# A change to a kernel

A Trainium2 kernel in raw Bass. Each change is traced through the code before it is run; then its result is given, and at the end why.

## The inputs

From the reference program:

~~~python
kernel_name = 'mk_dlrm_tower_d1_rec_r8_e1b013'
~~~

The reference program's inputs, by name, type and shape:

~~~text
r_dense_features: float32 [2048, 128]
ids: int32 [2048, 26]
tbl_0: float32 [125000, 128]
tbl_1: float32 [1000, 128]
tbl_2: float32 [12500, 128]
tbl_3: float32 [1250, 128]
tbl_4: float32 [1000, 128]
tbl_5: float32 [1000, 128]
tbl_6: float32 [12500, 128]
tbl_7: float32 [1250, 128]
tbl_8: float32 [1000, 128]
tbl_9: float32 [1250, 128]
tbl_10: float32 [1000, 128]
tbl_11: float32 [12500, 128]
tbl_12: float32 [12500, 128]
tbl_13: float32 [12500, 128]
tbl_14: float32 [1000, 128]
tbl_15: float32 [1000, 128]
tbl_16: float32 [12500, 128]
tbl_17: float32 [1000, 128]
tbl_18: float32 [12500, 128]
tbl_19: float32 [1000, 128]
tbl_20: float32 [1000, 128]
tbl_21: float32 [1250, 128]
tbl_22: float32 [1250, 128]
tbl_23: float32 [1250, 128]
tbl_24: float32 [12500, 128]
tbl_25: float32 [1250, 128]
W_top1: float32 [607, 512]
b_top1: float32 [512]
W_top2: float32 [512, 256]
b_top2: float32 [256]
W_top3: float32 [256, 1]
~~~

## The kernel

This version passes the check below.

~~~python
import concourse.bass as bass
from concourse import mybir
from contextlib import ExitStack
NUM_TABLES = 26
FEATURES = NUM_TABLES + 1
DIM = 128
P = 128
BATCH = 2048
CHUNK = 256
CHUNKS = BATCH // CHUNK
TILES_PER_CHUNK = CHUNK // P
HIDDEN1, HIDDEN2 = 512, 256
ROWS = [125000, 1000, 12500, 1250, 1000, 1000, 12500, 1250, 1000, 1250, 1000, 12500, 12500, 12500,
        1000, 1000, 12500, 1000, 12500, 1000, 1000, 1250, 1250, 1250, 12500, 1250]
PICKED = [1, 4, 5, 8, 10, 14]
GATHERED = [f for f in range(NUM_TABLES) if f not in PICKED]
PICK_ROWS = 1000
PICK_PARTS = 125
PICK_PER_PART = PICK_ROWS // PICK_PARTS
ONEHOTS = (len(PICKED) + 1) // 2
HALVES = [range(ONEHOTS), range(ONEHOTS, len(PICKED))]
AHEAD = 2
ORDER = [0] + [1 + f for f in GATHERED] + [1 + f for f in PICKED]
MOVED = 1 + len(GATHERED)
POSITIONS = 32
GROUP = 4
GROUPS = [list(range(a, min(a + GROUP, MOVED))) for a in range(0, MOVED, GROUP)]
BLOCKS = 4
SLOTS = 7
SECONDS = FEATURES - 1
QUADS = 8
GRAM_GROUPS = P // (BLOCKS * QUADS)
L1_BLOCKS, L2_BLOCKS = HIDDEN1 // P, HIDDEN2 // P
def slots_of(j):
    return min(SLOTS, SECONDS - SLOTS * j)
def build(nc, dense, ids, ids_rows, tables, w_pairs, w_dense, b1, w2, b2, w3, identity, row_ids, out):
    fp32, fp32r, i32 = mybir.dt.float32, mybir.dt.float32r, mybir.dt.int32
    ALU = mybir.AluOpType
    ACT = mybir.ActivationFunctionType
    N = len(PICKED)
    NG = len(GROUPS)
    assert NG % 2 == 0, "each bank of transposes serves every second group"
    HALF = NG // 2
    ctx = ExitStack()
    with ctx:
        def sb(name, shape, dt):
            return ctx.enter_context(nc.sbuf_tensor(name, shape, dt))
        def sem(name):
            return ctx.enter_context(nc.semaphore(name))
        idx = sb("idx", [P, 2, NUM_TABLES], i32)
        rows = sb("rows", [P, 2, MOVED, DIM], fp32)
        xt = sb("xt", [P, 2, P, POSITIONS], fp32)
        pairs = sb("pairs", [P, SLOTS, P], fp32)
        pairs_high = sb("pairs_high", [P, SLOTS, CHUNK], fp32r)
        pairs_low = sb("pairs_low", [P, SLOTS, CHUNK], fp32r)
        dense_high = sb("dense_high", [P, CHUNK], fp32r)
        dense_low = sb("dense_low", [P, CHUNK], fp32r)
        hidden = sb("hidden", [P, 4, CHUNK], fp32)
        h1, h2 = hidden[:, 0:2, :], hidden[:, 2:4, :]
        h1_high = sb("h1_high", [P, L1_BLOCKS, CHUNK], fp32r)
        h1_low = sb("h1_low", [P, L1_BLOCKS, CHUNK], fp32r)
        wp_high = sb("wp_high", [P, L1_BLOCKS, SLOTS, P], fp32r)
        wp_low = sb("wp_low", [P, L1_BLOCKS, SLOTS, P], fp32r)
        wd_high = sb("wd_high", [P, HIDDEN1], fp32r)
        wd_low = sb("wd_low", [P, HIDDEN1], fp32r)
        w2_high = sb("w2_high", [P, L1_BLOCKS, HIDDEN2], fp32r)
        w2_low = sb("w2_low", [P, L1_BLOCKS, HIDDEN2], fp32r)
        w3s = sb("w3s", [P, L2_BLOCKS], fp32)
        b1s = sb("b1s", [P, L1_BLOCKS], fp32)
        b2s = sb("b2s", [P, L2_BLOCKS], fp32)
        ident = sb("ident", [P, P], fp32)
        row_id = sb("row_id", [PICK_PARTS, PICK_PER_PART], fp32)
        tab_high = sb("tab_high", [PICK_PARTS, N, PICK_PER_PART, DIM], fp32r)
        tab_low = sb("tab_low", [PICK_PARTS, N, PICK_PER_PART, DIM], fp32r)
        ids32 = sb("ids32", [PICK_PARTS, N, CHUNK], i32)
        onehot = sb("onehot", [PICK_PARTS, ONEHOTS, PICK_PER_PART, CHUNK], fp32r)
        tab_raw = xt[0:PICK_PARTS, :, :, :].rearrange("p c s f -> p (c s f)").rearrange(
            "p (u n) -> p u n", n=PICK_PER_PART * DIM)
        w_raw = sb("w_raw", [P, L1_BLOCKS * HIDDEN2], fp32)
        y = w_raw[0:1, 0:CHUNK]
        raw = {"pairs": pairs[:].rearrange("p k s -> p (k s)"), "hidden": hidden[:].rearrange("p m s -> p (m s)"),
               "w_raw": w_raw[:]}
        BLOCK_HELD = ["pairs", "hidden", "w_raw", "hidden"]
        CUTS = [(BLOCK_HELD[m], w_pairs[m], SLOTS * P, wp_high[:, m, :, :].rearrange("p k n -> p (k n)"),
                 wp_low[:, m, :, :].rearrange("p k n -> p (k n)")) for m in range(L1_BLOCKS)]
        CUTS += [("w_raw", w_dense, 2 * HIDDEN1, wd_high[:], wd_low[:]),
                 ("hidden", w2, L1_BLOCKS * HIDDEN2, w2_high[:].rearrange("p k n -> p (k n)"),
                  w2_low[:].rearrange("p k n -> p (k n)"))]
        DENSE_CUT = L1_BLOCKS
        wd_sum = raw["w_raw"][:, 0:HIDDEN1]
        p_tr = ctx.enter_context(nc.psum_tensor("p_tr", [P, 2, GROUP, P], fp32))
        p_gram = ctx.enter_context(nc.psum_tensor("p_gram", [P, 2, QUADS, P], fp32))
        p_out = ctx.enter_context(nc.psum_tensor("p_out", [P, 2, 512], fp32))
        idx_loaded = [sem(f"idx_loaded{c}") for c in range(2)]
        dense_loaded = [sem(f"dense_loaded{c}") for c in range(2)]
        rows_free = sem("rows_free")
        gathered = [[sem(f"gathered{c}_{g}") for g in range(NG)] for c in range(2)]
        ids_loaded = [sem(f"ids_loaded{h}") for h in range(2)]
        ident_loaded = sem("ident_loaded")
        row_id_loaded = sem("row_id_loaded")
        tab_loaded = [sem(f"tab_loaded{u}") for u in range(N)]
        weights_loaded = sem("weights_loaded")
        raw_loaded = [sem(f"raw_loaded{n}") for n in range(len(CUTS))]
        w_highs = sem("w_highs")
        w_lows = sem("w_lows")
        wd_added = sem("wd_added")
        zeroed = sem("zeroed")
        tab_highs = sem("tab_highs")
        tab_lows = sem("tab_lows")
        onehot_ready = sem("onehot_ready")
        transposed = [sem(f"transposed{b}") for b in range(2)]
        tr_taken = [sem(f"tr_taken{b}") for b in range(2)]
        gram_ready = sem("gram_ready")
        gram_taken = {"act": sem("gram_taken_act"), "dve": sem("gram_taken_dve")}
        highs_cut = sem("highs_cut")
        lows_cut = sem("lows_cut")
        h1_highs = sem("h1_highs")
        h1_lows = sem("h1_lows")
        out_ready = [sem(f"out_ready{b}") for b in range(2)]
        out_taken = [sem(f"out_taken{b}") for b in range(2)]
        y_stored = sem("y_stored")
        def wait(eng, s, count):
            if not isinstance(count, int) or count > 0:
                eng.wait_ge(s, count)
        def tr_count(i, c, g):
            return (2 * i + c) * HALF + g // 2
        def gram_count(i, c, k):
            return (TILES_PER_CHUNK * i + c) * GRAM_GROUPS + k
        PICK_USES = [(N + 1) // 2, N // 2]
        L1_USES = L1_BLOCKS // 2
        LAYER_USES = [L1_USES + 1 + 1, L1_USES + 1]
        def out_count(i, b, stage, n=0):
            before = {"pick": 0, "l1": PICK_USES[b], "l2": PICK_USES[b] + L1_USES,
                      "l3": PICK_USES[b] + L1_USES + 1}[stage]
            steps = 0 if isinstance(i, int) and i == 0 else i * PICK_USES[b] + (i - 1) * LAYER_USES[b]
            if isinstance(i, int) and i == CHUNKS and stage != "pick":
                before -= PICK_USES[b]
            return steps + before + n
        block = ctx.enter_context(nc.Block())
        @block.sync
        def _(sp):
            def load_indices(i, c):
                if not (isinstance(i, int) and i == 0):
                    wait(sp, transposed[0], tr_count(i - 1, c, NG))
                    wait(sp, transposed[1], tr_count(i - 1, c, NG))
                sp.dma_start(idx[:, c, :], ids[bass.ds(i * CHUNK + c * P, P), :]).then_inc(idx_loaded[c], 16)
            def load_dense(i, c):
                sp.dma_start(rows[:, c, 0, :], dense[bass.ds(i * CHUNK + c * P, P), :]).then_inc(dense_loaded[c], 16)
            def load_tile(i, c):
                load_indices(i, c)
                load_dense(i, c)
            def load_ids(i, half):
                if not (isinstance(i, int) and i == 0):
                    wait(sp, onehot_ready, N * (i - 1) + HALVES[half][-1] + 1)
                for u in HALVES[half]:
                    sp.dma_start(ids32[:, u, :],
                                 ids_rows[PICKED[u]:PICKED[u] + 1, bass.ds(i * CHUNK, CHUNK)]
                                 .to_broadcast([PICK_PARTS, CHUNK])).then_inc(ids_loaded[half], 16)
            load_indices(0, 0)
            for u in range(N):
                sp.dma_start(tab_raw[:, u, :], tables[PICKED[u]].rearrange("(p k) d -> p (k d)", k=PICK_PER_PART)
                             ).then_inc(tab_loaded[u], 16)
                if u == 0:
                    sp.dma_start(row_id[:], row_ids).then_inc(row_id_loaded, 16)
                    load_ids(0, 0)
            load_ids(0, 1)
            load_dense(0, 0)
            sp.dma_start(ident[:], identity).then_inc(ident_loaded, 16)
            load_tile(0, 1)
            with sp.Fori(1, CHUNKS) as i:
                load_ids(i, 0)
                load_tile(i, 0)
                load_ids(i, 1)
                load_tile(i, 1)
        @block.gpsimd
        def _(pool):
            def gather_tile(i, c):
                wait(pool, idx_loaded[c], 16 * (i + 1))
                for g, group in enumerate(GROUPS):
                    if not (isinstance(i, int) and i == 0):
                        wait(pool, transposed[g % 2], tr_count(i - 1, c, g) + 1)
                        pool.sem_inc(rows_free, 1)
                    for pos in group:
                        if pos:
                            f = GATHERED[pos - 1]
                            pool.indirect_dma_start(
                                rows[:, c, pos, :], None, tables[f],
                                bass.IndirectOffsetOnAxis(idx[:, c, f:f + 1], 0)).then_inc(gathered[c][g], 16)
            for c in range(TILES_PER_CHUNK):
                gather_tile(0, c)
            with pool.Fori(1, CHUNKS) as i:
                for c in range(TILES_PER_CHUNK):
                    gather_tile(i, c)
        @block.tensor
        def _(pe):
            def claim(i, b, stage, n=0):
                wait(pe, out_taken[b], out_count(i, b, stage, n))
            def pick(i, picks):
                for u in picks:
                    claim(i, u % 2, "pick", u // 2)
                    wait(pe, onehot_ready, N * i + u + 1)
                    if isinstance(i, int) and i == 0:
                        wait(pe, tab_lows, u + 1)
                    for k in range(PICK_PER_PART):
                        for part in (tab_high, tab_low):
                            last = nc.tensor.matmul(p_out[:, u % 2, 0:CHUNK], part[:, u, k, :],
                                                    onehot[:, u % ONEHOTS, k, :],
                                                    start=(k == 0 and part is tab_high),
                                                    stop=(k == PICK_PER_PART - 1 and part is tab_low))
                    last.then_inc(out_ready[u % 2], 1)
            def transpose(i, c, groups):
                for g in groups:
                    group = GROUPS[g]
                    if g == 0:
                        wait(pe, dense_loaded[c], 16 * (i + 1))
                    n_dma = len([pos for pos in group if pos])
                    wait(pe, gathered[c][g], 16 * n_dma * (i + 1))
                    wait(pe, tr_taken[g % 2], tr_count(i, c, g))
                    for q, pos in enumerate(group):
                        last = nc.tensor.transpose(p_tr[:, g % 2, q, :], rows[:, c, pos, :], ident[:])
                    last.then_inc(transposed[g % 2], 1)
            def gram_tile(i, c):
                if c == 0:
                    for b in range(2):
                        wait(pe, out_taken[b], out_count(i, b, "l1"))
                for b in range(2):
                    wait(pe, tr_taken[b], tr_count(i, c, NG))
                x = xt[:, c, :, :].rearrange("p (k q s) f -> p k q s f", s=BLOCKS, q=QUADS)
                for k in range(GRAM_GROUPS):
                    for taken in gram_taken.values():
                        wait(pe, taken, gram_count(i, c, k - 1))
                    for q in range(QUADS):
                        last = nc.tensor.matmul(p_gram[:, k % 2, q, 0:BLOCKS * SECONDS], x[:, k, q, :, :].rearrange("p s f -> p (s f)"),
                                                x[:, k, q, :, 1:1 + SECONDS], start=True, stop=True)
                    last.then_inc(gram_ready, 1)
            def layer1(i, m):
                if m == 0:
                    wait(pe, highs_cut, 2 * TILES_PER_CHUNK * i)
                claim(i, m % 2, "l1", m // 2)
                cols = slice(m * P, (m + 1) * P)
                terms = [(wd_high[:, cols], wd_low[:, cols], dense_high[:], dense_low[:])]
                terms += [(wp_high[:, m, k, :], wp_low[:, m, k, :], pairs_high[:, k, :], pairs_low[:, k, :])
                          for k in range(SLOTS)]
                for k, (w_high, w_low, x_high, x_low) in enumerate(terms):
                    nc.tensor.matmul(p_out[:, m % 2, 0:CHUNK], w_high, x_high, start=(k == 0), stop=False)
                    nc.tensor.matmul(p_out[:, m % 2, 0:CHUNK], w_low, x_high, start=False, stop=False)
                if m == 0:
                    wait(pe, lows_cut, 2 * TILES_PER_CHUNK * i)
                for k, (w_high, w_low, x_high, x_low) in enumerate(terms):
                    last = nc.tensor.matmul(p_out[:, m % 2, 0:CHUNK], w_high, x_low, start=False,
                                            stop=(k == SLOTS))
                last.then_inc(out_ready[m % 2], 1)
            def layer2(i, m):
                if m == 0:
                    for b in range(2):
                        wait(pe, out_taken[b], out_count(i, b, "l2"))
                    wait(pe, h1_highs, L1_BLOCKS * i)
                cols = slice(m * P, (m + 1) * P)
                for k in range(L1_BLOCKS):
                    nc.tensor.matmul(p_out[:, m, 0:CHUNK], w2_high[:, k, cols], h1_high[:, k, :],
                                     start=(k == 0), stop=False)
                    nc.tensor.matmul(p_out[:, m, 0:CHUNK], w2_low[:, k, cols], h1_high[:, k, :],
                                     start=False, stop=False)
                if m == 0:
                    wait(pe, h1_lows, L1_BLOCKS * i)
                for k in range(L1_BLOCKS):
                    last = nc.tensor.matmul(p_out[:, m, 0:CHUNK], w2_high[:, k, cols], h1_low[:, k, :],
                                            start=False, stop=(k == L1_BLOCKS - 1))
                last.then_inc(out_ready[m], 1)
            def layer3(i):
                for b in range(2):
                    wait(pe, out_taken[b], out_count(i, b, "l3"))
                for k in range(L2_BLOCKS):
                    last = nc.tensor.matmul(p_out[0:1, 0, 0:CHUNK], w3s[:, k:k + 1], h2[:, k, :],
                                            start=(k == 0), stop=(k == L2_BLOCKS - 1))
                last.then_inc(out_ready[0], 1)
            thirds = [range(at, at + 2) for at in range(0, NG, 2)]
            def step(i, layers=True, last=False):
                pick(i, HALVES[0][AHEAD:])
                for n, groups in enumerate(thirds):
                    if isinstance(i, int) and n == 0:
                        wait(pe, ident_loaded, 16)
                    transpose(i, 0, groups)
                    pick(i, HALVES[1][n:n + 1])
                if layers:
                    for m in range(L1_BLOCKS):
                        layer1(i, m)
                else:
                    wait(pe, zeroed, 2)
                gram_tile(i, 0)
                for m, groups in enumerate(thirds):
                    transpose(i, 1, groups)
                    if layers and m < L2_BLOCKS:
                        layer2(i, m)
                if layers:
                    layer3(i)
                if not last:
                    pick(i + 1, HALVES[0][:AHEAD])
                gram_tile(i, 1)
            pick(0, HALVES[0][:AHEAD])
            step(0, layers=False)
            wait(pe, weights_loaded, 3 * 16)
            wait(pe, w_lows, len(CUTS))
            with pe.Fori(1, CHUNKS - 1) as i:
                step(i)
            step(CHUNKS - 1, last=True)
            for m in range(L1_BLOCKS):
                layer1(CHUNKS, m)
            for m in range(L2_BLOCKS):
                layer2(CHUNKS, m)
            layer3(CHUNKS)
        def copy_group(copy, c, g, done):
            group = GROUPS[g]
            src = p_tr[:, g % 2, 0:len(group), :].rearrange("p f s -> p s f")
            copy(xt[:, c, :, group[0]:group[-1] + 1], src).then_inc(done, 1)
        def copy_gram(copy, k, blocks, done):
            x = pairs[:].rearrange("p g (k q s) -> p g k s q", s=BLOCKS, q=QUADS)
            for s in blocks:
                for j in range(BLOCKS):
                    n = slots_of(j)
                    at = s * SECONDS + SLOTS * j
                    last = copy(x[32 * j:32 * j + 32, 0:n, k, s, :],
                                p_gram[32 * s:32 * s + 32, k % 2, :, at:at + n].rearrange("p q g -> p g q"))
            last.then_inc(done, 1)
        @block.scalar
        def _(act):
            copy = nc.scalar.copy
            def load_raw(n):
                held, dram, width, _, _ = CUTS[n]
                before = [m for m in range(n) if CUTS[m][0] == held]
                if before:
                    act.wait_ge(w_lows, before[-1] + 1)
                act.dma_start(raw[held][:, 0:width], dram).then_inc(raw_loaded[n], 16)
            for u in range(N):
                act.wait_ge(tab_loaded[u], 16)
                copy(tab_high[:, u, :, :].rearrange("p k d -> p (k d)"), tab_raw[:, u, :]).then_inc(tab_highs, 1)
            for n in range(3):
                load_raw(n)
            for to, of in ((b1s, b1), (b2s, b2), (w3s, w3)):
                act.dma_start(to[:], of).then_inc(weights_loaded, 16)
            def cut_weights(cuts):
                for n in cuts:
                    held, _, width, high, _ = CUTS[n]
                    if n == DENSE_CUT:
                        act.wait_ge(wd_added, 1)
                        copy(high, wd_sum).then_inc(w_highs, 1)
                    else:
                        act.wait_ge(raw_loaded[n], 16)
                        copy(high, raw[held][:, 0:width]).then_inc(w_highs, 1)
            def take_picked(i, picks):
                for u in picks:
                    b = u % 2
                    act.wait_ge(out_ready[b], out_count(i, b, "pick", u // 2 + 1))
                    copy(xt[:, :, :, MOVED + u],
                         p_out[:, b, 0:CHUNK].rearrange("p (c s) -> p c s", c=2)).then_inc(out_taken[b], 1)
            def take_transposes(i, c, groups):
                for g in groups:
                    act.wait_ge(transposed[1], tr_count(i, c, g) + 1)
                    copy_group(copy, c, g, tr_taken[1])
            def take_gram(i, c):
                wait(act, lows_cut, 2 * (TILES_PER_CHUNK * i + c))
                for k in range(GRAM_GROUPS):
                    act.wait_ge(gram_ready, gram_count(i, c, k + 1))
                    copy_gram(copy, k, (0, 1), gram_taken["act"])
            def cut_highs(i, c):
                at = slice(c * P, (c + 1) * P)
                act.wait_ge(tr_taken[0], tr_count(i, c, 0) + 1)
                copy(dense_high[:, at], xt[:, c, :, 0]).then_inc(highs_cut, 1)
                for taken in gram_taken.values():
                    act.wait_ge(taken, gram_count(i, c, GRAM_GROUPS))
                copy(pairs_high[:, :, at], pairs[:]).then_inc(highs_cut, 1)
            def take_layer1(i, blocks=range(L1_BLOCKS)):
                for m in blocks:
                    act.wait_ge(out_ready[m % 2], out_count(i, m % 2, "l1", m // 2 + 1))
                    if m >= 2:
                        act.wait_ge(h1_lows, L1_BLOCKS * (i - 1) + m - 1)
                    nc.scalar.activation(h1[:, m % 2, :], p_out[:, m % 2, 0:CHUNK], ACT.Relu,
                                         bias=b1s[:, m:m + 1]).then_inc(out_taken[m % 2], 1)
                    act.wait_ge(out_taken[m % 2], out_count(i, m % 2, "l1", m // 2 + 1))
                    copy(h1_high[:, m, :], h1[:, m % 2, :]).then_inc(h1_highs, 1)
            def take_layer2(i, blocks=range(L2_BLOCKS)):
                for m in blocks:
                    act.wait_ge(out_ready[m], out_count(i, m, "l2", 1))
                    nc.scalar.activation(h2[:, m, :], p_out[:, m, 0:CHUNK], ACT.Relu,
                                         bias=b2s[:, m:m + 1]).then_inc(out_taken[m], 1)
            def take_layer3(i):
                act.wait_ge(out_ready[0], out_count(i, 0, "l3", 1))
                copy(y, p_out[0:1, 0, 0:CHUNK]).then_inc(out_taken[0], 1)
                act.wait_ge(out_taken[0], out_count(i, 0, "l3", 1))
                act.dma_start(out[:, bass.ds((i - 1) * CHUNK, CHUNK)], y).then_inc(y_stored, 16)
            def step(i, layers=True, last=False):
                take_picked(i, HALVES[0][AHEAD:])
                for n in range(HALF):
                    take_transposes(i, 0, [2 * n + 1])
                    take_picked(i, HALVES[1][n:n + 1])
                if layers:
                    take_layer1(i)
                else:
                    cut_weights(range(0, 3))
                    load_raw(3)
                    load_raw(4)
                take_gram(i, 0)
                cut_highs(i, 0)
                if not layers:
                    cut_weights(range(3, 5))
                    load_raw(5)
                for n in range(HALF):
                    take_transposes(i, 1, [2 * n + 1])
                    if layers and n < L2_BLOCKS:
                        take_layer2(i, [n])
                if layers:
                    take_layer3(i)
                take_gram(i, 1)
                if not last:
                    take_picked(i + 1, HALVES[0][:AHEAD])
                cut_highs(i, 1)
                if layers:
                    act.wait_ge(y_stored, 16 * i)
                else:
                    cut_weights([5])
            act.wait_ge(tab_lows, N)
            take_picked(0, HALVES[0][:AHEAD])
            step(0, layers=False)
            act.wait_ge(weights_loaded, 3 * 16)
            with act.Fori(1, CHUNKS - 1) as i:
                step(i)
            step(CHUNKS - 1, last=True)
            take_layer1(CHUNKS)
            take_layer2(CHUNKS)
            take_layer3(CHUNKS)
            act.wait_ge(y_stored, 16 * CHUNKS)
        @block.vector
        def _(dve):
            copy = nc.vector.tensor_copy
            def make_onehots(i, half, tables):
                dve.wait_ge(ids_loaded[half], 16 * len(HALVES[half]) * (i + 1))
                for u in tables:
                    if not (isinstance(i, int) and i == 0 and half == 0):
                        chunk, before = (i, u - ONEHOTS) if half else (i - 1, u + ONEHOTS if u + ONEHOTS < N else u)
                        dve.wait_ge(out_ready[before % 2], out_count(chunk, before % 2, "pick", before // 2 + 1))
                    for k in range(PICK_PER_PART):
                        last = nc.vector.tensor_scalar(onehot[:, u % ONEHOTS, k, :], ids32[:, u, :],
                                                       row_id[:, k:k + 1], None, ALU.is_equal)
                    last.then_inc(onehot_ready, 1)
            def cut_lows(i, c):
                at = slice(c * P, (c + 1) * P)
                dve.wait_ge(highs_cut, 2 * (TILES_PER_CHUNK * i + c) + 1)
                nc.vector.tensor_tensor(dense_low[:, at], xt[:, c, :, 0], dense_high[:, at].bitcast(fp32),
                                        ALU.subtract).then_inc(lows_cut, 1)
                dve.wait_ge(highs_cut, 2 * (TILES_PER_CHUNK * i + c) + 2)
                nc.vector.tensor_tensor(pairs_low[:, :, at], pairs[:], pairs_high[:, :, at].bitcast(fp32),
                                        ALU.subtract).then_inc(lows_cut, 1)
            def take_transposes(i, c, groups=range(0, NG, 2)):
                for g in groups:
                    dve.wait_ge(transposed[0], tr_count(i, c, g) + 1)
                    copy_group(copy, c, g, tr_taken[0])
            def take_gram(i, c, groups=range(GRAM_GROUPS)):
                if 0 in groups:
                    wait(dve, highs_cut, 2 * (TILES_PER_CHUNK * i + c))
                for k in groups:
                    dve.wait_ge(gram_ready, gram_count(i, c, k + 1))
                    copy_gram(copy, k, (2, 3), gram_taken["dve"])
            def cut_h1(i, m):
                dve.wait_ge(h1_highs, L1_BLOCKS * (i - 1) + m + 1)
                nc.vector.tensor_tensor(h1_low[:, m, :], h1[:, m % 2, :], h1_high[:, m, :].bitcast(fp32),
                                        ALU.subtract).then_inc(h1_lows, 1)
            def step(i, first=False, last=False):
                make_onehots(i, 1, HALVES[1][:1])
                if not first:
                    cut_lows(i - 1, 1)
                for n in range(HALF):
                    take_transposes(i, 0, [2 * n])
                    if HALVES[1][n + 1:n + 2]:
                        make_onehots(i, 1, HALVES[1][n + 1:n + 2])
                if first:
                    make_onehots(1, 0, [0])
                    cut_weights(range(0, 3))
                    dve.wait_ge(w_lows, 1)
                    nc.vector.memset(pairs[:, slots_of(BLOCKS - 1):, :], 0.0).then_inc(zeroed, 1)
                else:
                    for m in range(L1_BLOCKS):
                        if not last and m < ONEHOTS:
                            make_onehots(i + 1, 0, [m])
                        cut_h1(i, m)
                take_gram(i, 0, range(GRAM_GROUPS - 1))
                if first:
                    make_onehots(1, 0, [1])
                take_gram(i, 0, [GRAM_GROUPS - 1])
                if not first:
                    dve.wait_ge(out_ready[1], out_count(i, 1, "l1", L1_USES))
                cut_lows(i, 0)
                if first:
                    cut_weights(range(3, 5))
                take_transposes(i, 1)
                if first:
                    make_onehots(1, 0, HALVES[0][2:])
                take_gram(i, 1)
                if first:
                    cut_weights([5])
            def cut_table(u):
                dve.wait_ge(tab_highs, u + 1)
                nc.vector.tensor_tensor(tab_low[:, u, :, :].rearrange("p k d -> p (k d)"), tab_raw[:, u, :],
                                        tab_high[:, u, :, :].rearrange("p k d -> p (k d)").bitcast(fp32),
                                        ALU.subtract).then_inc(tab_lows, 1)
            def cut_weights(cuts):
                for n in cuts:
                    held, _, width, high, low = CUTS[n]
                    whole = raw[held][:, 0:width]
                    if n == DENSE_CUT:
                        dve.wait_ge(raw_loaded[n], 16)
                        nc.vector.tensor_tensor(wd_sum, whole[:, 0:HIDDEN1], whole[:, HIDDEN1:], ALU.add
                                                ).then_inc(wd_added, 1)
                        whole = wd_sum
                    dve.wait_ge(w_highs, n + 1)
                    nc.vector.tensor_tensor(low, whole, high.bitcast(fp32), ALU.subtract).then_inc(w_lows, 1)
            for u in range(2):
                cut_table(u)
            dve.wait_ge(row_id_loaded, 16)
            make_onehots(0, 0, [0])
            for u in range(2, N):
                cut_table(u)
            make_onehots(0, 0, range(1, ONEHOTS))
            dve.wait_ge(tab_lows, N)
            nc.vector.memset(xt[:, :, :, FEATURES:], 0.0).then_inc(zeroed, 1)
            step(0, first=True)
            with dve.Fori(1, CHUNKS - 1) as i:
                step(i)
            step(CHUNKS - 1, last=True)
            cut_lows(CHUNKS - 1, 1)
            for m in range(L1_BLOCKS):
                cut_h1(CHUNKS, m)
def kernel(**inputs):
    import numpy as np
    import concourse.bacc as bacc
    from concourse import mybir as _mybir
    from concourse.bass_utils import run_bass_kernel_spmd
    nc = bacc.Bacc("TRN2", target_bir_lowering=False, num_devices=1)
    arrays = {}
    def give(name, a):
        a = np.ascontiguousarray(a)
        arrays[name] = a
        return nc.dram_tensor(name, a.shape, _mybir.dt.from_np(a.dtype), kind="ExternalInput").ap()
    ids = np.asarray(inputs["ids"])
    w1 = np.asarray(inputs["W_top1"])
    n_pairs = FEATURES * (FEATURES - 1) // 2
    w_pairs = np.zeros((BLOCKS, 32, SLOTS, HIDDEN1), w1.dtype)
    for b in range(1, FEATURES):
        j, slot = (b - 1) // SLOTS, (b - 1) % SLOTS
        for a in range(b):
            f, g = sorted((ORDER[a], ORDER[b]))
            w_pairs[j, a, slot] = w1[DIM + f * FEATURES - f * (f + 1) // 2 + g - f - 1]
    w_dense = np.stack([w1[:DIM], w1[DIM + n_pairs:]], axis=1)
    out = nc.dram_tensor("y_out", (BATCH, 1), _mybir.dt.from_np(w1.dtype), kind="ExternalOutput").ap()
    build(
        nc,
        dense=give("dense", inputs["r_dense_features"]),
        ids=give("ids", ids),
        ids_rows=give("ids_rows", ids.T),
        tables=[give(f"tbl_{f}", inputs[f"tbl_{f}"]) for f in range(NUM_TABLES)],
        w_pairs=give("w_pairs", w_pairs.reshape(P, SLOTS, L1_BLOCKS, P).transpose(2, 0, 1, 3).reshape(
            L1_BLOCKS, P, SLOTS * P)),
        w_dense=give("w_dense", w_dense.reshape(P, 2 * HIDDEN1)),
        b1=give("b1", np.asarray(inputs["b_top1"]).reshape(L1_BLOCKS, P).T),
        w2=give("w2", np.asarray(inputs["W_top2"]).reshape(L1_BLOCKS, P, HIDDEN2).transpose(1, 0, 2)
                .reshape(P, L1_BLOCKS * HIDDEN2)),
        b2=give("b2", np.asarray(inputs["b_top2"]).reshape(L2_BLOCKS, P).T),
        w3=give("w3", np.asarray(inputs["W_top3"]).reshape(L2_BLOCKS, P).T),
        identity=give("identity", np.eye(P, dtype=np.float32)),
        row_ids=give("row_ids", np.arange(PICK_ROWS, dtype=np.float32).reshape(PICK_PARTS, PICK_PER_PART)),
        out=out.rearrange("b o -> o b"),
    )
    r = run_bass_kernel_spmd(nc, [arrays], core_ids=[0])
    return r.results[0]["y_out"]
~~~

## The check

Each version is built for the chip and then run in the instruction-level simulator with its race detector on. The run must end, and the outputs must be finite and agree with the reference within bounds. A version can fail by a data race, a semaphore race, a deadlock, NaN or inf, wrong values, a read of memory that it has not written, or a refusal by the build. The simulator fills memory that was never written with NaN and refuses most reads of bytes that still belong to an earlier tile. The race detector takes semaphore waits and drains, with what follows from them, as order. Queue order serves between TensorE's matmuls and transposes, except in the row-tile case below; on another engine it does not order a compute instruction's write after an earlier compute instruction's read, whatever the distance. It also counts as data races, when nothing orders them, two engines on one PSUM bank and 32-partition quadrant, reads included; two matmuls from different row tiles of one tiling mode into one bank and quadrant; and two Pool instructions in which different Q7 cores both read or both write the same 16 partitions, the cores being counted from each operand's start partition. A wait on an engine's compute instruction covers its earlier compute instructions. Most reads of SBUF or PSUM bytes last written under another tensor's name are refused, padding included.

## Change 1, to the kernel above

~~~diff
--- before.py
+++ after.py
@@ -19,7 +19,8 @@
 PICK_PER_PART = PICK_ROWS // PICK_PARTS
 ONEHOTS = (len(PICKED) + 1) // 2
 HALVES = [range(ONEHOTS), range(ONEHOTS, len(PICKED))]
-AHEAD = 2
+PICKED_AHEAD = [1, 0]
+PICKED_AFTER = [[2, 3], [4], [5]]
 ORDER = [0] + [1 + f for f in GATHERED] + [1 + f for f in PICKED]
 MOVED = 1 + len(GATHERED)
 POSITIONS = 32
@@ -141,10 +142,12 @@
         def _(sp):
             def load_indices(i, c):
                 if not (isinstance(i, int) and i == 0):
-                    wait(sp, transposed[0], tr_count(i - 1, c, NG))
-                    wait(sp, transposed[1], tr_count(i - 1, c, NG))
+                    for g, group in enumerate(GROUPS):
+                        wait(sp, gathered[c][g], 16 * len([pos for pos in group if pos]) * i)
                 sp.dma_start(idx[:, c, :], ids[bass.ds(i * CHUNK + c * P, P), :]).then_inc(idx_loaded[c], 16)
             def load_dense(i, c):
+                if not (isinstance(i, int) and i == 0):
+                    wait(sp, transposed[0], tr_count(i - 1, c, 0) + 1)
                 sp.dma_start(rows[:, c, 0, :], dense[bass.ds(i * CHUNK + c * P, P), :]).then_inc(dense_loaded[c], 16)
             def load_tile(i, c):
                 load_indices(i, c)
@@ -276,28 +279,29 @@
                 last.then_inc(out_ready[0], 1)
             thirds = [range(at, at + 2) for at in range(0, NG, 2)]
             def step(i, layers=True, last=False):
-                pick(i, HALVES[0][AHEAD:])
                 for n, groups in enumerate(thirds):
-                    if isinstance(i, int) and n == 0:
+                    if isinstance(i, int) and i == 0 and n == 0:
                         wait(pe, ident_loaded, 16)
                     transpose(i, 0, groups)
-                    pick(i, HALVES[1][n:n + 1])
+                    pick(i, PICKED_AFTER[n])
                 if layers:
                     for m in range(L1_BLOCKS):
                         layer1(i, m)
                 else:
                     wait(pe, zeroed, 2)
                 gram_tile(i, 0)
+                if not layers:
+                    pick(i + 1, PICKED_AHEAD)
                 for m, groups in enumerate(thirds):
                     transpose(i, 1, groups)
                     if layers and m < L2_BLOCKS:
                         layer2(i, m)
                 if layers:
                     layer3(i)
-                if not last:
-                    pick(i + 1, HALVES[0][:AHEAD])
+                    if not last:
+                        pick(i + 1, PICKED_AHEAD)
                 gram_tile(i, 1)
-            pick(0, HALVES[0][:AHEAD])
+            pick(0, sorted(PICKED_AHEAD))
             step(0, layers=False)
             wait(pe, weights_loaded, 3 * 16)
             wait(pe, w_lows, len(CUTS))
@@ -355,8 +359,8 @@
                          p_out[:, b, 0:CHUNK].rearrange("p (c s) -> p c s", c=2)).then_inc(out_taken[b], 1)
             def take_transposes(i, c, groups):
                 for g in groups:
-                    act.wait_ge(transposed[1], tr_count(i, c, g) + 1)
-                    copy_group(copy, c, g, tr_taken[1])
+                    act.wait_ge(transposed[g % 2], tr_count(i, c, g) + 1)
+                    copy_group(copy, c, g, tr_taken[g % 2])
             def take_gram(i, c):
                 wait(act, lows_cut, 2 * (TILES_PER_CHUNK * i + c))
                 for k in range(GRAM_GROUPS):
@@ -389,10 +393,9 @@
                 act.wait_ge(out_taken[0], out_count(i, 0, "l3", 1))
                 act.dma_start(out[:, bass.ds((i - 1) * CHUNK, CHUNK)], y).then_inc(y_stored, 16)
             def step(i, layers=True, last=False):
-                take_picked(i, HALVES[0][AHEAD:])
                 for n in range(HALF):
-                    take_transposes(i, 0, [2 * n + 1])
-                    take_picked(i, HALVES[1][n:n + 1])
+                    take_transposes(i, 0, [2 * n + 1] if layers else [2 * n, 2 * n + 1])
+                    take_picked(i, PICKED_AFTER[n])
                 if layers:
                     take_layer1(i)
                 else:
@@ -405,21 +408,21 @@
                     cut_weights(range(3, 5))
                     load_raw(5)
                 for n in range(HALF):
-                    take_transposes(i, 1, [2 * n + 1])
+                    take_transposes(i, 1, [2 * n + 1] if layers else [2 * n, 2 * n + 1])
                     if layers and n < L2_BLOCKS:
                         take_layer2(i, [n])
                 if layers:
                     take_layer3(i)
                 take_gram(i, 1)
                 if not last:
-                    take_picked(i + 1, HALVES[0][:AHEAD])
+                    take_picked(i + 1, PICKED_AHEAD)
                 cut_highs(i, 1)
                 if layers:
                     act.wait_ge(y_stored, 16 * i)
                 else:
                     cut_weights([5])
             act.wait_ge(tab_lows, N)
-            take_picked(0, HALVES[0][:AHEAD])
+            take_picked(0, sorted(PICKED_AHEAD))
             step(0, layers=False)
             act.wait_ge(weights_loaded, 3 * 16)
             with act.Fori(1, CHUNKS - 1) as i:
@@ -464,39 +467,42 @@
                 dve.wait_ge(h1_highs, L1_BLOCKS * (i - 1) + m + 1)
                 nc.vector.tensor_tensor(h1_low[:, m, :], h1[:, m % 2, :], h1_high[:, m, :].bitcast(fp32),
                                         ALU.subtract).then_inc(h1_lows, 1)
-            def step(i, first=False, last=False):
-                make_onehots(i, 1, HALVES[1][:1])
-                if not first:
-                    cut_lows(i - 1, 1)
-                for n in range(HALF):
-                    take_transposes(i, 0, [2 * n])
-                    if HALVES[1][n + 1:n + 2]:
-                        make_onehots(i, 1, HALVES[1][n + 1:n + 2])
-                if first:
-                    make_onehots(1, 0, [0])
-                    cut_weights(range(0, 3))
-                    dve.wait_ge(w_lows, 1)
-                    nc.vector.memset(pairs[:, slots_of(BLOCKS - 1):, :], 0.0).then_inc(zeroed, 1)
-                else:
-                    for m in range(L1_BLOCKS):
-                        if not last and m < ONEHOTS:
-                            make_onehots(i + 1, 0, [m])
-                        cut_h1(i, m)
-                take_gram(i, 0, range(GRAM_GROUPS - 1))
-                if first:
-                    make_onehots(1, 0, [1])
-                take_gram(i, 0, [GRAM_GROUPS - 1])
-                if not first:
-                    dve.wait_ge(out_ready[1], out_count(i, 1, "l1", L1_USES))
+            def first_step():
+                for u in HALVES[1]:
+                    make_onehots(0, 1, [u])
+                cut_weights([0])
+                dve.wait_ge(w_lows, 1)
+                nc.vector.memset(pairs[:, slots_of(BLOCKS - 1):, :], 0.0).then_inc(zeroed, 1)
+                make_onehots(1, 0, [0])
+                take_gram(0, 0, [0])
+                make_onehots(1, 0, [1])
+                take_gram(0, 0, range(1, GRAM_GROUPS))
+                cut_lows(0, 0)
+                cut_weights(range(1, 5))
+                for k in range(GRAM_GROUPS):
+                    take_gram(0, 1, [k])
+                    if k == 1:
+                        make_onehots(1, 0, [2])
+                make_onehots(1, 1, HALVES[1][:1])
+                cut_weights([5])
+                make_onehots(1, 1, HALVES[1][1:2])
+            def step(i, last=False):
+                take_transposes(i, 0, [0])
+                make_onehots(i, 1, HALVES[1][2:])
+                take_transposes(i, 0, range(2, NG, 2))
+                cut_lows(i - 1, 1)
+                for m in range(L1_BLOCKS):
+                    if not last and m < ONEHOTS:
+                        make_onehots(i + 1, 0, [m])
+                    cut_h1(i, m)
+                take_gram(i, 0)
+                take_transposes(i, 1, [0])
+                dve.wait_ge(out_ready[1], out_count(i, 1, "l1", L1_USES))
                 cut_lows(i, 0)
-                if first:
-                    cut_weights(range(3, 5))
-                take_transposes(i, 1)
-                if first:
-                    make_onehots(1, 0, HALVES[0][2:])
+                take_transposes(i, 1, range(2, NG, 2))
+                if not last:
+                    make_onehots(i + 1, 1, HALVES[1][:2])
                 take_gram(i, 1)
-                if first:
-                    cut_weights([5])
             def cut_table(u):
                 dve.wait_ge(tab_highs, u + 1)
                 nc.vector.tensor_tensor(tab_low[:, u, :, :].rearrange("p k d -> p (k d)"), tab_raw[:, u, :],
@@ -522,7 +528,7 @@
             make_onehots(0, 0, range(1, ONEHOTS))
             dve.wait_ge(tab_lows, N)
             nc.vector.memset(xt[:, :, :, FEATURES:], 0.0).then_inc(zeroed, 1)
-            step(0, first=True)
+            first_step()
             with dve.Fori(1, CHUNKS - 1) as i:
                 step(i)
             step(CHUNKS - 1, last=True)
~~~

### Trace

1. The hunks, in order.
- Constants: `AHEAD` goes; `PICKED_AHEAD = [1, 0]` and `PICKED_AFTER = [[2, 3], [4], [5]]` come.
- SP: `load_indices` waits on all `gathered[c][g]` instead of `transposed`; `load_dense` gets its own wait on `transposed[0]`. Buffers `idx`, `rows[:, c, 0, :]`.
- PE: picks are reordered (`p_out` banks 0 and 1, `onehot` slots). In step 0 the next chunk's picks move before `transpose(0, 1, ...)`. The `ident_loaded` wait stays only for chunk 0.
- ACT: in step 0 it copies even groups as well, so it touches `transposed[0]`, `tr_taken[0]` and `p_tr` bank 0. Picks are reordered.
- DVE: `step(0, first=True)` becomes `first_step()`. It takes no transposes, runs `cut_weights([0])` early, `cut_weights(range(1, 5))` later and `cut_weights([5])` near the end. The loop step has `cut_lows(i - 1, 1)` and the one-hots moved.

2. Constants. N = 6, ONEHOTS = 3, MOVED = 21, and groups start at 0, 4, 8, 12, 16, 20, so NG = 6 and HALF = 3. The pick order is 1, 0, 2, 3, 4, 5. Bank 0 sees 0, 2, 4 and bank 1 sees 1, 3, 5, so `u // 2` still counts uses per bank. ACT takes them in the same order. The startup uses `sorted(...)` on both sides. The counts agree.

3. SP `idx`. Can the new index load overwrite indices still being read? For i = 1, c = 0, g = 0 it waits for 16*3*1 = 48, and for group 5 (only pos 20) for 16. These are the full totals, so all gathers of tile 0 of chunk 0 have landed. Chunk 1's gathers of tile 0 need `idx_loaded[0]` at 32, which comes only from this load, so no later increment mixes in. Closed by `wait(pool, idx_loaded[c], 16 * (i + 1))`.

4. SP `rows[:, c, 0, :]`. Its only reader is the g = 0 transpose. The wait is `tr_count(i - 1, c, 0) + 1`, which is 1 for (1, 0), 4 for (1, 1) and 7 for (2, 0). PE raises `transposed[0]` in that order on the last transpose of the group. This covers the read.

5. `tr_taken[0]` now has two incrementing engines. ACT gives 1..6 in chunk 0 and DVE gives 7 onward. DVE's first needs `transposed[0]` at 7, which PE issues after waiting for `tr_taken[0]` at `tr_count(1, 0, 0)` = 6. The two sets are ordered. ACT's writes into `xt` follow `act.wait_ge(tab_lows, N)`, so the aliased `tab_raw` is already dead. The padding memset touches columns 27 and up, apart from ACT's columns.

6. Chunk 0 one-hots. `make_onehots(0, 1, [3])` waits for pick 0, [4] for pick 1 and [5] for pick 2. PE issues 0 and 1 at startup and 2 after transposes 0 and 1, which ACT drains. Then 3, 4 and 5 follow. `make_onehots(1, 0, [0])` waits for pick 3 (bank 1, count 2) and for ids (1, 0), which SP loads once `onehot_ready` is 3. DVE gets past these.

7. The weight cuts in step 0, as interleaved with the Gram groups. ACT's order, from lines the diff leaves as they were, is `cut_weights(range(0, 3))`, `load_raw(3)`, `load_raw(4)`, `take_gram(i, 0)`. `load_raw(n)` waits `act.wait_ge(w_lows, before[-1] + 1)`. The holders are pairs, hidden, w_raw, hidden, w_raw, hidden. For n = 3 the earlier user of `hidden` is 1, so ACT waits for `w_lows` at 2. For n = 4 it is 2, so ACT waits for 3. Who gives the second `w_lows`? Only DVE's `cut_weights`. `cut_weights([0])` gives 1. The second comes from `cut_weights(range(1, 5))`, which follows `take_gram(0, 0, range(1, GRAM_GROUPS))` and `cut_lows(0, 0)`.

8. Can DVE finish those Gram groups without ACT? PE's `gram_tile(0, 0)` waits on both entries of `gram_taken` at k - 1, with GRAM_GROUPS = 4.
- k = 0 waits for -1 and k = 1 for 0, both skipped by `wait`. `gram_ready` reaches 2.
- k = 2 waits for `gram_taken["act"]` at 1. ACT gives it only inside `take_gram(0, 0)`, behind `load_raw(3)`.
- DVE takes k = 0, makes one-hot 1 and takes k = 1. At k = 2 it waits for `gram_ready` at 3.

So ACT waits for DVE's `w_lows` 2, DVE waits for PE's `gram_ready` 3, and PE waits for ACT's `gram_taken` 1. All three are strict program positions, and no DMA or Pool instruction increments any of these semaphores. The cycle closes on every schedule. In the earlier version DVE did `cut_weights(range(0, 3))` before any Gram take, so `w_lows` reached 3 first.

9. Is something else met before that point? The `pairs` memset follows `dve.wait_ge(w_lows, 1)`, and w_lows 1 follows ACT's high cut through `w_highs`. PE's `wait(pe, zeroed, 2)` then orders the memset before the DVE copies into slots 5 and 6. `copy_gram` has ACT on quadrants 0, 1 and DVE on 2, 3 of `p_gram`, and ACT has not begun. `p_tr` in chunk 0 is written by PE and read by ACT alone, guarded by `tr_taken`. Nothing is unordered up to there.

10. Beyond the stop, briefly. In `first_step`, `cut_lows(0, 0)` reads `pairs` and `take_gram(0, 1, [0])` on DVE writes it. The earlier version had DVE's transposes raise `tr_taken[0]` in between, which PE waited for; now ACT raises them, and DVE's remaining waits there are `highs_cut` and `gram_ready`. That write-after-read could be unordered, but it lies after the cycle and cannot be reached. In the loop step, groups 2 and 4 still follow `cut_lows(i, 0)`, and `layer1`'s wait for `lows_cut` at 4i covers the moved `cut_lows(i - 1, 1)`.

11. Weighing. The three-engine cycle in chunk 0 is certain and comes first. The possible race on `pairs` is later and stays unreached. The forecast is a hang with ACT at `load_raw(3)`, DVE at Gram group 2 and PE at its third Gram group.

Verdict before the run: it deadlocks (chance of passing: 2 in 100).

### Result

The version deadlocked.

~~~text
DeadlockException: Deadlock detected!
simulate(): machine quiescent with 17 timeline(s) still parked — deadlock:
  core 0 I-1831: parked on SemWait { wait: SyncWait { sync_type: semaphore, id: 135, ant_name: Some("w_lows"), wait_mode: sem_ge_imm, wait_value: Some(2), wait_reg: None }, receive_overhead_ns: 4 }
  core 0 I-2460: parked on SemWait { wait: SyncWait { sync_type: semaphore, id: 145, ant_name: Some("gram_ready"), wait_mode: sem_ge_imm, wait_value: Some(3), wait_reg: None }, receive_overhead_ns: 7 }
  core 0 I-2990: parked on SemWait { wait: SyncWait { sync_type: semaphore, id: 141, ant_name: Some("transposed0"), wait_mode: sem_ge_reg, wait_value: None, wait_reg: Some("SP_tmp_163") }, receive_overhead_ns: 0 }
[cut]
~~~

## Trying a fix

Steps 7 and 8 found it: the waits for `w_lows` 2 and `gram_ready` 3 are ACT's and DVE's sides of the cycle; SP's on `transposed0` follows. The list is cut. DVE must give `w_lows` 2 and 3 before any Gram take, as `cut_weights(range(0, 3))` did.

~~~diff
--- before.py
+++ after.py
@@ -471,5 +471,5 @@
                 for u in HALVES[1]:
                     make_onehots(0, 1, [u])
-                cut_weights([0])
+                cut_weights(range(0, 3))
                 dve.wait_ge(w_lows, 1)
                 nc.vector.memset(pairs[:, slots_of(BLOCKS - 1):, :], 0.0).then_inc(zeroed, 1)
@@ -479,5 +479,5 @@
                 take_gram(0, 0, range(1, GRAM_GROUPS))
                 cut_lows(0, 0)
-                cut_weights(range(1, 5))
+                cut_weights(range(3, 5))
                 for k in range(GRAM_GROUPS):
                     take_gram(0, 1, [k])
~~~

ACT makes highs 0 to 2 before `load_raw(3)`, so `w_lows` reaches 3 without Gram work. Step 10's suspected race on `pairs` becomes reachable, but `w_lows` 4 follows `cut_lows(0, 0)`, ACT waits for it in `load_raw(5)` before its transposes of tile 1, and their `tr_taken` leads through PE to `gram_ready` 5, which DVE awaits. The remaining risk is an unseen ordering fault in the reordered loop. Chance of passing: 87 in 100.

The patched version passed the check.

The run confirms that the cycle is gone and that no race shows in the simulator; the patched version was not run on a chip. The patch cures the fault. It gives up one part of the change, the delay of cuts 1 and 2 past Gram groups. "before any Gram take" is too strong: groups 0 and 1 need nothing that ACT does after `load_raw(3)`, so those cuts could also stand between them and group 2. Leaving DVE's cuts as change 1 has them and moving `load_raw(3)` and `load_raw(4)` behind ACT's `cut_highs(i, 0)` is another cure by the code, not run. Directly behind `take_gram(i, 0)` they would still deadlock, since DVE's `cut_lows(0, 0)` stands before cut 1 and waits for `highs_cut` from `cut_highs(i, 0)`.

## Why change 1 failed

The rule that decides is the code's own: a reload of a shared staging buffer waits for the low cut of its last user, so that cut must not stand behind work that needs something the reloading engine does only after that reload. Before the change the place of `cut_weights(range(0, 3))` ensured this. A chip would hang too: the Trainium skill's page on debugging hangs lists an unsatisfiable set of semaphore waits as a cause.

The trace in hindsight. The verdict before the run was right, by the real cause; steps 7 and 8 decided it.

Step 10 is false where it says "DVE's remaining waits there are `highs_cut` and `gram_ready`". `cut_weights(range(1, 5))` stands between `cut_lows(0, 0)` and `take_gram(0, 1, [0])`. For the dense cut, DVE raises `wd_added`, ACT waits for it before raising `w_highs` to 5, and DVE waits for that 5. This orders the read of `pairs` before the later write. Step 11 repeats the false doubt with "possible race on `pairs`". The patched version keeps the same chain in `cut_weights(range(3, 5))`, and its run reports no race.

The first run settled the cycle only. The pass of the patched version then covers, in the simulator, the closings that the deadlock kept from being reached.

To carry over. When the last use of a staging buffer is moved, list for every reload of the buffer the increment that frees it, and check that this increment does not stand behind work that needs something the reloading engine does only after that reload.
